# A change to a kernel

A Trainium2 kernel in Tile for eight cores. Each change is traced through the code before it is run; then its result is given, and at the end why.

## The inputs

From the reference program:

~~~python
kernel_name = 'mk_early_fusion_d1_tok_img1024_r4_6f1664'
~~~

The reference program's inputs, by name, type and shape, before any split over the cores:

~~~text
x: bfloat16 [16, 512, 256, 4]
txt: bfloat16 [16, 128, 256]
L0_tok_weight: bfloat16 [256, 4]
L0_tok_weighted_sum: bfloat16 [256, 256]
L0_attn_Wq: bfloat16 [256, 256]
L0_attn_bq: bfloat16 [256]
L0_attn_Wk: bfloat16 [256, 256]
L0_attn_bk: bfloat16 [256]
L0_attn_Wv: bfloat16 [256, 256]
L0_attn_bv: bfloat16 [256]
L0_attn_Wo: bfloat16 [256, 256]
L0_attn_bo: bfloat16 [256]
L0_ffn_sim_matrix: bfloat16 [256, 16]
L0_ffn_gates: bfloat16 [16]
L0_ffn_q_proj: bfloat16 [16, 256, 128]
L0_ffn_k_proj: bfloat16 [16, 256, 128]
L0_ffn_v_proj: bfloat16 [16, 256, 128]
L0_ffn_o_proj: bfloat16 [16, 128, 256]
~~~

## The kernel

This version passes the check below. Lines that stand in the diff are not repeated here, as marked.

~~~python
import numpy as np
from concourse import bass, mybir
from concourse.libnrt import PhysicalAddress, get_dma_mask_from_physical, logical_to_physical_core_id
from concourse.masks import make_identity
ACT = mybir.ActivationFunctionType
OP = mybir.AluOpType
AX = mybir.AxisListType
F32 = mybir.dt.float32
BF = mybir.dt.bfloat16
CORES = ("core_a", "core_b", "hbm")
NB = 2
NT = 5
P = 128
def input_shard_spec():
    return {"x": (CORES, None, None, None), "txt": (CORES, None, None)}
def kernel(tc, ins, outs):
    nc = tc.nc
    out = outs[0]
    x, txt = ins["x"], ins["txt"]
    recv = nc.dram_tensor("recv", [8 * NB, NT * P, 256], BF)
    wdr = nc.dram_tensor("wdr", [NB * NT, 16 * P], BF)
# ... lines 22 to 28 stand in the diff
            return pp.tile([P, 2, 512], F32, tag="s", name="s")
        def acc():
            return pp.tile([P, 512], F32, tag="acc", name="acc", bufs=1)
        def mbank():
            return pp.tile([P, 512], F32, tag="m", name="m", bufs=2)
        def tbank(shape, dt=BF):
            return pp.tile(shape, dt, tag="t", name="t", bufs=1)
        xs = {(b, t): two_k(f"x{b}{t}") for b in range(NB) for t in range(4)}
        txts = cp.tile([P, NB, 256], BF, name="txts")
        stage = four_k("stage")
        ws_n = stage[:, 0:512].rearrange("p (h i) -> p h i", h=2)
        wbc = stage[:, 512:1536]
        wnat = four_k("wnat")
        wn = {n: wnat[:, 512 * i:512 * i + 512].rearrange("p (h i) -> p h i", h=2) for i, n in enumerate("qkvo")}
        def load_x(b, t):
            nc.sync.dma_start(out=xs[b, t][:], in_=x[b, t * P:(t + 1) * P, :, :].rearrange("p i d -> p (i d)"))
        def load_w(n):
            nc.scalar.dma_start(out=wn[n], in_=ins[f"L0_attn_W{n}"][:, :].rearrange("(h p) i -> p h i", p=P))
        ident = cp.tile([P, P], BF, name="ident")
        make_identity(nc, ident[:])
        nc.sync.dma_start(out=ws_n, in_=ins["L0_tok_weighted_sum"][:, :].rearrange("(h p) i -> p h i", p=P))
        nc.scalar.dma_start(out=wbc, in_=ins["L0_tok_weight"][:, :].rearrange("o d -> (o d)").partition_broadcast(P))
        load_x(0, 0)
        load_w("o")
        load_x(0, 1)
        bv = cp.tile([P, 2], BF, name="bv")
        nc.scalar.dma_start(out=bv[:], in_=ins["L0_attn_bv"][:].rearrange("(h p) -> p h", p=P))
        bo = cp.tile([P, 256], BF, name="bo")
        nc.scalar.dma_start(out=bo[:], in_=ins["L0_attn_bo"][:].partition_broadcast(P))
        load_x(0, 2)
        nc.scalar.dma_start(out=txts[:], in_=txt[:, :, :].rearrange("b p c -> p b c"))
        load_x(0, 3)
        for n in "qkv":
            load_w(n)
        brow = wp.tile([P, 8, P], BF, name="brow", tag="xw", bufs=5)[0:1, :, :].rearrange("p a c -> p (a c)").rearrange("p (n h d) -> p n h d", n=2, d=32)
        nc.vector.memset(brow[:, 0, :, :], 0.0)
        nc.vector.memset(brow[:, 1, :, :], 1.0)
        for n in range(2):
            nc.sync.dma_start(out=brow[:, n, :, 0:16], in_=ins["L0_attn_b" + "qk"[n]][:].rearrange("(o h d) -> o h d", o=1, d=16))
        for t in range(4):
            load_x(1, t)
        sim = cp.tile([P, 2, 16], BF, name="sim")
        nc.sync.dma_start(out=sim[:], in_=ins["L0_ffn_sim_matrix"][:, :].rearrange("(p h) e -> p h e", p=P))
        gt = cp.tile([P, 16], BF, name="gt")
        nc.sync.dma_start(out=gt[:], in_=ins["L0_ffn_gates"][:].partition_broadcast(P))
        wq, wk, wv = (cp.tile([P, 16, 2, 128], BF, name=f"moe_{n}") for n in "qkv")
        wo = cp.tile([P, 16, 256], BF, name="moe_o")
        for n, w in (("q", wq), ("k", wk), ("v", wv)):
            nc.sync.dma_start(out=w[:], in_=ins[f"L0_ffn_{n}_proj"][:, :, :].rearrange("e (p h) c -> p e h c", p=P))
        nc.sync.dma_start(out=wo[:], in_=ins["L0_ffn_o_proj"][:, :, :].rearrange("e h c -> h e c"))
        onesf = cp.tile([P, P], F32, name="onesf")
        nc.vector.memset(onesf[:], 1.0)
        mj = cp.tile([P, 4], F32, name="mj")
        nc.vector.memset(mj[:], 0.0)
        for j in range(4):
            nc.vector.memset(mj[32 * j:32 * j + 32, j:j + 1], 1.0)
        mhalf = cp.tile([P, 16], F32, name="mhalf")
        nc.gpsimd.memset(mhalf[:], -0.5)
# ... lines 87 to 96 stand in the diff
                for oh in range(2):
                    nc.tensor.transpose(ps[:, ch, oh, :], src[:, oh, ch * P:(ch + 1) * P], ident[:])
            eng(dst_view, ps)
        wc = four_k("wc")[:].rearrange("p (a d o) -> p a d o", a=2, d=4)
        wsT = cp.tile([P, 2, 256], BF, name="wsT")
        transposed(ws_n, wsT, lambda d, ps: nc.vector.tensor_copy(d[:], ps[:].rearrange("p a b c -> p a (b c)")))
        wbv = wbc.rearrange("p (o d) -> p d o", d=4)
        for ih in range(2):
            for d in range(4):
# ... lines 106 to 112 stand in the diff
        b2 = cp.tile([P, 256], F32, name="b2")
        simf = cp.tile([P, 2, 16], F32, name="simf")
        sn = cp.tile([P, 2, 16], BF, name="sn")
        snn = cp.tile([P, 16], F32, name="snn")
        sig = cp.tile([P, 16], F32, name="sig")
        hb = cp.tile([P, NB, NT, 256], F32, name="hb")
        xn1T = cp.tile([P, NB, 2, NT * P], BF, name="xn1T")
# ... lines 120 to 139 stand in the diff
            nc.vector.tensor_scalar(va[:, 0:1], mv[:, 1:2], 1e-5, None, op0=OP.add)
            if norm:
                nc.vector.tensor_scalar(va[:, 1:2], mv[:, 1:2], 256.0, 1e-36, op0=OP.mult, op1=OP.max)
# ... lines 143 to 155 stand in the diff
            n = 1
            for d in rhs.shape[1:]:
                n *= d
            nc.tensor.matmul(out_, lhsT=lhsT, rhs=rhs, start=start, stop=stop)
            now[0] += max(n, 64) / 1950.0 + 0.003
        def tp(out_, in_):
            nc.tensor.transpose(out_, in_, ident[:])
            now[0] += P / 1950.0 + 0.003
        def take(tag):
            free[tag].sort()
            return free[tag].pop(0)
        def give(tag, after=0.0, n=1):
            free[tag] += [now[0] + after] * n
        def on_act(cost):
            act[0] = max(act[0], now[0] + 0.25) + cost
            return act[0] - now[0]
        def on_dve(cost, start=0.2):
            dve[0] = max(dve[0], now[0] + start) + cost
            return dve[0] - now[0] + 0.1
        def ready_at(w):
            t = 0.0
            for item in w:
                if isinstance(item, float):
                    t = max(t, item)
                elif isinstance(item, tuple) or item == "prep":
                    if item not in done:
                        return None
                    t = max(t, done[item])
                else:
                    if not free[item]:
                        return None
                    t = max(t, min(free[item]))
            return t
        def run(procs):
            procs = [[g, ()] for g in procs]
            while procs:
                best, first = None, None
                for p in procs:
                    t = ready_at(p[1])
                    if t is None:
                        continue
                    if t <= now[0]:
                        best = p
                        break
                    if first is None or t < first:
                        first = t
                if best is None:
                    assert first is not None, [p[1] for p in procs]
                    now[0] = first
                    continue
                try:
                    best[1] = tuple(next(best[0]))
                except StopIteration:
                    procs.remove(best)
        def after(us):
            return now[0] + us
        def prep():
            for n, dst in (("o", woT), ("q", wqkT[0]), ("k", wqkT[1]), ("v", wvT)):
                yield ["m"]
                take("m")
                ps = mbank()[:].bitcast(BF)[:, 0:512].rearrange("p (a b c) -> p a b c", a=2, b=2)
                for ch in range(2):
                    for oh in range(2):
                        tp(ps[:, ch, oh, :], wn[n][:, oh, ch * P:(ch + 1) * P])
                for ch in range(2):
                    if n in "qk":
                        nc.scalar.copy(dst[:, ch, :, 0:16], ps[:, ch, :, :].rearrange("p a (h d) -> p (a h) d", d=16))
                    else:
                        nc.scalar.copy(dst[:, ch, :], ps[:, ch, :, :].rearrange("p a c -> p (a c)"))
                give("m", on_act(0.5))
                if n == "o":
                    yield ["acc", act[0] + 0.1]
                    take("acc")
                    ps = acc()
                    for ch in range(2):
                        mm(ps[:, 0:256], bv[:, ch:ch + 1].to_broadcast([P, P]), woT[:, ch, :], ch == 0, ch == 1)
                    nc.vector.tensor_add(b2[:], ps[:, 0:256], bo[:])
                    done[("b2",)] = now[0]
                    give("acc", on_dve(0.35))
                    yield ["acc"]
                    take("acc")
                    ps = acc()
                    for n in range(2):
                        for g in range(4):
                            mm(ps[:, 4 * n + g:4 * n + g + 1], brow[0:1, n, 4 * g:4 * g + 4, :].rearrange("p a c -> p (a c)"),
                               brow[0:1, 1, 0, 31:32], True, True)
                    nc.vector.tensor_copy(bqkf[:].rearrange("p a b -> p (a b)"), ps[:, 0:8])
                    give("acc", on_dve(0.1))
            done["prep"] = after(on_act(0.0))
        def prep_router():
            nc.vector.tensor_mul(simf[:], sim[:], sim[:])
            yield ["acc"]
            take("acc")
            ps = acc()
            for ch in range(2):
                mm(ps[:, 0:16], onesf[:], simf[:, ch, :], ch == 0, ch == 1)
            nc.vector.tensor_scalar(snn[:], ps[:, 0:16], 1e-24, None, op0=OP.max)
            give("acc", on_dve(0.1))
            nc.gpsimd.tensor_tensor(snn[:], snn[:], mhalf[:], op=OP.pow)
            nc.vector.tensor_mul(sn[:], sim[:], snn[:].unsqueeze(1).to_broadcast([P, 2, 16]))
            nc.scalar.activation(sig[:], gt[:], ACT.Tanh, scale=0.5)
            nc.vector.tensor_scalar(sig[:], sig[:], 0.5, 0.5, op0=OP.mult, op1=OP.add)
            done[("router",)] = after(4.0)
        def tok(b, t):
            if t < 4:
                tag = "t" if b else "s"
                yield [tag]
                take(tag)
                pt = tbank([P, 8, P])[:] if b else pp.tile([P, 2048], BF, tag="s", name="sx")[:, 0:1024].rearrange("p (a c) -> p a c", a=8)
                xv = xs[b, t][:].rearrange("p (h i d) -> p h d i", h=2, d=4)
                for ih in range(2):
                    for d in range(4):
                        tp(pt[:, ih * 4 + d, :], xv[:, ih, d, :])
                xT = wp.tile([P, 8, P], BF, name="xT", tag="xw", bufs=5)
                nc.scalar.copy(xT[:, 0:4, :], pt[:, 0:4, :])
                nc.vector.tensor_copy(xT[:, 4:8, :], pt[:, 4:8, :])
                lat = max(on_act(0.5), on_dve(0.35))
                give(tag, lat)
                give("pT")
                yield ["m", after(lat), ("b2",)]
                take("m")
                ph = mbank()
                for k in range(8):
                    mm(ph[:, 0:256], xT[:, k, :], wc[:, k // 4, k % 4, :], k == 0, k == 7)
                h = ph[:, 0:256]
            else:
                yield [("b2",)]
                h = txts[:, b, :]
            xn = wp.tile([P, 256], BF, name="xn1", bufs=4)
            norm_tile(h, xn[:])
            on_dve(0.5)
            dve[0] += 0.5
            lat = on_dve(0.5) + 0.4
            nc.vector.tensor_add(hb[:, b, t, :], h, b2[:])
            if t < 4:
                give("m", on_dve(0.35))
            yield ["t", after(lat)]
            take("t")
            pt = tbank([P, 2, P])
            for ch in range(2):
                tp(pt[:, ch, :], xn[:, ch * P:(ch + 1) * P])
            nc.scalar.copy(xn1T[:, b, :, t * P:(t + 1) * P], pt[:])
            lat = on_act(0.3)
            give("t", lat)
            done["tok", b, t] = after(lat)
            if b == 1 and all(("tok", b, i) in done for i in range(NT)):
                give("wb")
        def qkv(b):
            yield ["prep"] + [("tok", b, t) for t in range(NT)]
            for n in range(2):
                for g in range(4):
                    yield ["s"]
                    take("s")
                    ps = bank2()
                    pf = ps[:].rearrange("p a c -> p (a c)")
                    for lo, hi in ((0, 512), (512, 640)):
                        for ch in range(2):
# ... lines 313 to 322 stand in the diff
                ps = mbank()
                for ch in range(2):
# ... lines 325 to 400 stand in the diff
            for h in range(16):
                for kt in range(t + 1):
                    mm(pv[:, h, :], pT[b, t, h // 8, kt][:, h // 4 % 2, h % 4, :], v[:, b, kt, h, :], kt == 0, kt == t)
# ... lines 404 to 413 stand in the diff
            yield [after(lat), "t"]
            take("t")
# ... lines 416 to 422 stand in the diff
            yield [after(lat), "acc"]
            take("acc")
# ... lines 425 to 434 stand in the diff
            pt = tbank([P, 2, P])
# ... lines 436 to 442 stand in the diff
            yield [after(lat), "acc", ("router",)]
            take("acc")
# ... lines 445 to 476 stand in the diff
            take("t")
# ... lines 478 to 492 stand in the diff
                xT = xT2[b, t]
# ... lines 494 to 501 stand in the diff
                    ps = mbank()
                    for i in range(32):
                        if i % 8 == 0 and i:
                            yield []
                        a, m = wt[:, i // 2, i % 2, :], xw[i // 8][:, i // 2 % 4, i % 2, :]
                        if n == 2:
                            a, m = m, a
                        mm(ps[:, 0:P], a, m, i == 0, i == 31)
# ... lines 510 to 516 stand in the diff
            take("s")
            ps = bank2()
            pf = ps[:].rearrange("p a c -> p (a c)")
            for lo, hi in ((0, 512), (512, 640)):
                mm(pf[:, lo:hi], fq[:, b, t * P:(t + 1) * P], fk[:, b, lo:hi], True, True)
            m = wp.tile([P, 1], F32, name="fm")
            nc.vector.tensor_reduce(m[:], pf[:, 0:640], axis=AX.X, op=OP.max)
            nc.vector.tensor_scalar(m[:], m[:], -sc, None, op0=OP.mult)
            pr = wp.tile([P, 640], BF, name="pr")
            rsum = wp.tile([P, 1], F32, name="rsum", bufs=4)
            nc.scalar.activation(pr[:], pf[:, 0:640], ACT.Exp, scale=sc, bias=m[:], accum_out=rsum[:])
            nc.vector.reciprocal(rsum[:], rsum[:])
            lat = on_dve(0.8) + 0.9
            give("s", lat)
            yield [after(lat + 0.1), "t"]
            take("t")
            pt = tbank([P, NT, P])
            for kt in range(NT):
                tp(pt[:, kt, :], pr[:, kt * P:(kt + 1) * P])
            fpT = wp.tile([P, NT, P], BF, name="fpT")
            nc.scalar.copy(fpT[:], pt[:])
            give("t", 1.1)
            yield [after(1.2), "acc"]
            take("acc")
            po = acc()
            for kt in range(NT):
                mm(po[:, 0:P], fv[:, b, kt, :], fpT[:, kt, :], kt == 0, kt == NT - 1)
# ... lines 544 to 562 stand in the diff
        def routes(arm, r):
            base = arm.logical - arm.logical % 8
            dst = logical_to_physical_core_id(base, arm.node_id_4)
            mask = get_dma_mask_from_physical(logical_to_physical_core_id(base + r, arm.node_id_4), dst)
            return [i for i in range(16) if mask >> i & 1][:4], PhysicalAddress.from_phys(dst, node_id=arm.node_id_4)
        def send(c, s, b, t0, t1):
            for arm in tc.SwitchCoreId([mybir.EngineType.Pool], n=128):
                r = arm.logical % 8
                if r:
                    eng, pa = routes(arm, r)
                    c.remote_dma(recv[r * NB + b, t0 * P:t1 * P, :].rearrange("(t p) c -> p t c", p=P),
                                 outs_sb[:, b, t0:t1, :], remote_sem=c.sems[s], pid=pa.pnc, routing_id=pa.rid,
                                 dma_engine_mask=sum(1 << i for i in eng))
                elif s == 0:
                    c.wait_entry_barrier(synchronizes=[recv[:, :, :]])
        def collect(c, pieces):
            for arm in tc.SwitchCoreId([mybir.EngineType.Pool, mybir.EngineType.SP], n=128):
                for s, b, t0, t1 in pieces if arm.logical % 8 == 0 else ():
                    c.wait_inc(c.sems[s], sum(len(routes(arm, r)[0]) for r in range(1, 8)), acquire=[recv[:, :, :]])
                    tok = slice(t0 * P, t1 * P)
                    nc.sync.dma_start(out=out[:, :, :].rearrange("(r b) t c -> r b t c", b=NB)[1:8, b, tok, :],
                                      in_=recv[:, :, :].rearrange("(r b) t c -> r b t c", b=NB)[1:8, b, tok, :])
        def sends(c, s_, b, t0, t1):
            yield [("out", b, t) for t in range(t0, t1)]
            send(c, s_, b, t0, t1)
            done["sent", s_] = after(6.0)
        def collects(c, pieces):
            yield [("sent", p[0]) for p in pieces]
            collect(c, pieces)
        with tc.collective(replica_groups=[list(range(8))], sems=5, shared_outs=[recv[:, :, :]]) as c:
            with tc.manual_schedule(engines={mybir.EngineType.PE}):
# ... lines 594 to 600 stand in the diff
            collect(c, [(t, 1, 0 if t == 1 else t, t + 1) for t in range(1, NT)])
~~~

## The check

Each version is built for the chip and then run in the instruction-level simulator with its race detector on. The run must end, and the outputs must be finite and agree with the reference within bounds. A version can fail by a data race, a semaphore race, a deadlock, NaN or inf, wrong values, a read of memory that it has not written, or a refusal by the build. The simulator fills memory that was never written with NaN and refuses most reads of bytes that still belong to an earlier tile. Tile gives a tile its slot at its first write; tiles of one tag take their slots in the order in which the code first writes them, while other ready work may be reordered; a deadlock over slots is found when the kernel is built.

## Change 1, to the kernel above

~~~diff
--- before.py
+++ after.py
@@ -22,7 +22,7 @@
     with tc.sbuf_pool(name="const", bufs=1) as cp, tc.sbuf_pool(name="work", bufs=2) as wp, \
             tc.psum_pool(name="ps", bufs=2) as pp:
         def two_k(name):
-            return wp.tile([P, 1024], BF, name=name, tag="pT", bufs=16)
+            return wp.tile([P, 1024], BF, name=name, tag="pT", bufs=13)
         def four_k(name):
             return wp.tile([P, 2048], BF, name=name, tag="wb", bufs=7)
         def bank2():
@@ -87,10 +87,10 @@
         io16 = cp.tile([P, 16], F32, name="io16")
         nc.gpsimd.iota(io16[:], pattern=[[1, 16]], base=0, channel_multiplier=0, allow_small_or_imprecise_dtypes=True)
         warm = pp.tile([P, 512], F32, tag="acc", name="warm", bufs=1)
-        wsrc = cp.tile([P, 512], BF, name="wsrc")
-        nc.vector.memset(wsrc[:], 0.0)
+        wsrc = two_k("wsrc")
+        nc.vector.memset(wsrc[:, 0:512], 0.0)
         for _ in range(16):
-            nc.tensor.matmul(warm[:], lhsT=wsrc[:, 0:P], rhs=wsrc[:], start=True, stop=True)
+            nc.tensor.matmul(warm[:], lhsT=wsrc[:, 0:P], rhs=wsrc[:, 0:512], start=True, stop=True)
         def transposed(src, dst_view, eng):
             ps = tbank([P, 2, 2, P])
             for ch in range(2):
@@ -106,7 +106,7 @@
                 nc.vector.tensor_mul(wc[:, ih, d, :], wsT[:, ih, :], wbv[:, d, :])
         wqkT = [cp.tile([P, 2, 16, 32], BF, name=f"w{n}T") for n in "qk"]
         for w in wqkT:
-            nc.gpsimd.memset(w[:], 0.0)
+            nc.vector.memset(w[:, :, :, 16:32], 0.0)
         wvT = cp.tile([P, 2, 256], BF, name="wvT")
         woT = cp.tile([P, 2, 256], BF, name="woT")
         bqkf = cp.tile([P, 2, 4], F32, name="bqkf")
@@ -120,20 +120,26 @@
         qkT = cp.tile([P, NB, 2, 4, NT * P], BF, name="qkT")
         qT, kT = (qkT[:, :, n, :, :] for n in range(2))
         v = cp.tile([P, NB, NT, 16, 17], BF, name="v")
-        nc.gpsimd.memset(v[:], 1.0)
+        nc.gpsimd.memset(v[:, :, :, :, 16:17], 1.0)
         neg = cp.tile([P, P], F32, name="neg")
         nc.gpsimd.memset(neg[:], 0.0)
         nc.gpsimd.affine_select(out=neg[:], in_=neg[:], compare_op=OP.is_ge, fill=-1e30, base=0, pattern=[[-1, P]], channel_multiplier=1)
-        ab = cp.tile([P, 2, NB, 4], F32, name="ab")
+        h2 = cp.tile([P, NB, NT, 256], F32, name="h2")
+        sums = cp.tile([P, NB, NT, 16], F32, name="sums")
         fq = cp.tile([P, NB, NT * P], BF, name="fq")
         fk = cp.tile([P, NB, NT * P], BF, name="fk")
         fv = cp.tile([P, NB, NT, P], BF, name="fv")
         outs_sb = cp.tile([P, NB, NT, 256], BF, name="outs_sb")
+        redoing = [False]
+        def wt_(shape, dt, name, bufs=2):
+            if redoing[0]:
+                return wp.tile(shape, dt, name=name + "_r", bufs=1)
+            return wp.tile(shape, dt, name=name, bufs=bufs)
         def norm_tile(src, dst, norm=False):
-            st = wp.tile([P, 6], F32, name="st", bufs=4)
-            mv = wp.tile([P, 2], F32, name="mv", bufs=4)
-            va = wp.tile([P, 2], F32, name="va", bufs=4)
-            rs = wp.tile([P, 2], F32, name="rs", bufs=4)
+            st = wt_([P, 6], F32, name="st", bufs=4)
+            mv = wt_([P, 2], F32, name="mv", bufs=4)
+            va = wt_([P, 2], F32, name="va", bufs=4)
+            rs = wt_([P, 2], F32, name="rs", bufs=4)
             nc.vector.bn_stats(st[:], src)
             nc.vector.bn_aggr(mv[:], st[:])
             n = 1 + norm
@@ -143,13 +149,13 @@
             nc.gpsimd.tensor_tensor(rs[:, 0:n], va[:, 0:n], mhalf[:, 0:n], op=OP.pow)
             nc.vector.tensor_scalar(dst, src, mv[:, 0:1], rs[:, 0:1], op0=OP.subtract, op1=OP.mult)
             if norm:
-                rn = wp.tile([P, 1], F32, name="rn", bufs=4)
+                rn = wt_([P, 1], F32, name="rn", bufs=4)
                 nc.vector.tensor_scalar(rn[:], rs[:, 1:2], va[:, 0:1], rs[:, 0:1], op0=OP.mult, op1=OP.mult)
                 nc.vector.tensor_scalar(rn[:], rn[:], 1e12, None, op0=OP.min)
                 return rn
         now = [0.0]
         done = {}
-        free = {"s": [0.0, 0.0], "acc": [0.0], "t": [0.0], "m": [0.0, 0.0], "pT": [0.0] * 8, "wb": [0.0] * 4}
+        free = {"s": [0.0, 0.0], "acc": [0.0], "t": [0.0], "m": [0.0, 0.0], "pT": [0.0] * 5, "wb": [0.0] * 4}
         act = [0.0]
         dve = [0.0]
         def mm(out_, lhsT, rhs, start, stop):
@@ -313,10 +319,8 @@
                             mm(pf[:, lo:hi], wqkT[n][:, ch, 4 * g:4 * g + 4, :].rearrange("p a c -> p (a c)"), xn1T[:, b, ch, lo:hi], ch == 0, ch == 1)
                     dst = (qT, kT)[n][:, b, g, :]
                     nc.scalar.activation(dst, pf[:, 0:640], ACT.Identity, bias=bqkf[:, n, g:g + 1])
-                    nc.vector.tensor_reduce(ab[:, n, b, g:g + 1], dst, axis=AX.X, op=OP.max, apply_absolute_value=True)
                     lat = on_act(0.7)
                     give("s", lat)
-                    on_dve(0.75, lat)
             for t in range(NT):
                 yield ["m"]
                 take("m")
@@ -325,76 +329,94 @@
                     mm(ps[:, 0:256], xn1T[:, b, ch, t * P:(t + 1) * P], wvT[:, ch, :], ch == 0, ch == 1)
                 nc.vector.tensor_copy(v[:, b, t, :, 0:16], ps[:, 0:256].rearrange("p (h d) -> p h d", d=16))
                 give("m", on_dve(0.35))
-            nc.vector.tensor_mul(ab[:, 0, b, :], ab[:, 0, b, :], ab[:, 1, b, :])
-            hd = wp.tile([P, 4, 4], F32, name="hd")
-            nc.vector.tensor_mul(hd[:], ab[:, 0, b, :].unsqueeze(2).to_broadcast([P, 4, 4]), mj[:].unsqueeze(1).to_broadcast([P, 4, 4]))
-            yield [after(on_dve(0.2)), "acc"]
+            done["q", b] = after(0.8)
+        def true_max(b):
+            for qt in range(NT):
+                nk = (qt + 1) * P
+                mx = wp.tile([P, 4, 4, 32], BF, name="mx", bufs=1)
+                nc.vector.memset(mx[:], 0.0)
+                for h in range(16):
+                    g, j = h // 4, h % 4
+                    qh = wp.tile([P, P], BF, name="qh")
+                    nc.vector.tensor_scalar(qh[:], qT[:, b, g, qt * P:nk], mj[:, j:j + 1], None, op0=OP.mult)
+                    ps = bank2()
+                    pf = ps[:].rearrange("p a c -> p (a c)")
+                    for lo, hi in ((0, min(nk, 512)), (512, nk)):
+                        if lo < hi:
+                            nc.tensor.matmul(pf[:, lo:hi], lhsT=qh[:], rhs=kT[:, b, g, lo:hi], start=True, stop=True)
+                    nc.vector.tensor_add(pf[:, nk - P:nk], pf[:, nk - P:nk], neg[:])
+                    nc.vector.tensor_reduce(mx[:, g, j, 16:17], pf[:, 0:nk], axis=AX.X, op=OP.max, negate=True)
+                pt = tbank([P, 4, P])
+                for g in range(4):
+                    nc.tensor.transpose(pt[:, g, :], mx[:, g, :, :].rearrange("p a c -> p (a c)"), ident[:])
+                nc.vector.tensor_add(qT[:, b, :, qt * P:nk], qT[:, b, :, qt * P:nk], pt[:])
+        def checked(b):
+            yield [("sum", b, t) for t in range(NT)] + ["acc"]
             take("acc")
             ps = acc()
-            mm(ps[:, 0:16], onesf[:], hd[:].rearrange("p a b -> p (a b)"), True, True)
-            bd = wp.tile([P, 1], F32, name="bd")
-            nc.vector.tensor_reduce(bd[:], ps[:, 0:16], axis=AX.X, op=OP.max)
+            mn = wp.tile([P, 2], F32, name="mn")
+            ok = wp.tile([P, 1], F32, name="ok")
+            sm = sums[:, b, :, :].rearrange("p t h -> p (t h)")
+            nc.vector.tensor_reduce(mn[:, 0:1], sm, axis=AX.X, op=OP.max)
+            nc.vector.tensor_reduce(mn[:, 1:2], sm, axis=AX.X, op=OP.min)
+            nc.vector.tensor_scalar(ok[:], mn[:, 0:1], 1e30, None, op0=OP.is_lt)
+            nc.vector.scalar_tensor_tensor(ok[:], in0=mn[:, 1:2], scalar=1e-30, in1=ok[:], op0=OP.is_gt, op1=OP.mult)
+            mm(ps[:, 0:1], onesf[:], ok[:], True, True)
             fl = wp.tile([P, 1], mybir.dt.int32, name="fl")
-            nc.vector.tensor_scalar(fl[:], bd[:], 300.0, None, op0=OP.is_le)
-            lat = on_dve(0.2)
-            give("acc", lat)
-            yield [after(lat + 0.3)]
-            fix(b, fl)
-            done["q", b] = after(0.3)
-        def fix(b, fl):
-            safe = nc.values_load(fl[0:1, 0:1], engines=[mybir.EngineType.PE, mybir.EngineType.DVE], min_val=0, max_val=1)
+            nc.vector.tensor_scalar(fl[:], ps[:, 0:1], P - 0.5, None, op0=OP.is_gt)
+            give("acc", 2.0)
+            yield [after(2.0), ("proj", b), "acc"]
+            safe = nc.values_load(fl[0:1, 0:1], min_val=0, max_val=1)
             with tc.If(safe < 1):
-                for qt in range(NT):
-                    nk = (qt + 1) * P
-                    mx = wp.tile([P, 4, 4, 32], BF, name="mx", bufs=1)
-                    nc.vector.memset(mx[:], 0.0)
-                    for h in range(16):
-                        g, j = h // 4, h % 4
-                        qh = wp.tile([P, P], BF, name="qh")
-                        nc.vector.tensor_scalar(qh[:], qT[:, b, g, qt * P:nk], mj[:, j:j + 1], None, op0=OP.mult)
-                        ps = bank2()
-                        pf = ps[:].rearrange("p a c -> p (a c)")
-                        for lo, hi in ((0, min(nk, 512)), (512, nk)):
-                            if lo < hi:
-                                nc.tensor.matmul(pf[:, lo:hi], lhsT=qh[:], rhs=kT[:, b, g, lo:hi], start=True, stop=True)
-                        nc.vector.tensor_add(pf[:, nk - P:nk], pf[:, nk - P:nk], neg[:])
-                        nc.vector.tensor_reduce(mx[:, g, j, 16:17], pf[:, 0:nk], axis=AX.X, op=OP.max, negate=True)
-                    pt = tbank([P, 4, P])
-                    for g in range(4):
-                        nc.tensor.transpose(pt[:, g, :], mx[:, g, :, :].rearrange("p a c -> p (a c)"), ident[:])
-                    nc.vector.tensor_add(qT[:, b, :, qt * P:nk], qT[:, b, :, qt * P:nk], pt[:])
+                keep = now[0], act[0], dve[0], dict(free), dict(done)
+                now[0] = act[0] = dve[0] = 0.0
+                free.update({"s": [0.0, 0.0], "acc": [0.0], "t": [0.0], "m": [0.0, 0.0], "pT": [0.0] * 5, "wb": [0.0] * NT})
+                for k in [k for k in done if len(k) > 2 and k[1] == b and k[0] in ("exp", "w", "sum")]:
+                    del done[k]
+                redoing[0] = True
+                true_max(b)
+                run([scores(b)] + [chain(b, t) for t in range(NT)])
+                run([moe(b)])
+                redoing[0] = False
+                now[0], act[0], dve[0], old, olddone = keep
+                free.update(old)
+                done.clear()
+                done.update(olddone)
+            done["moe", b] = after(0.3)
         pT = {}
         def scores(b):
             yield [("q", b)]
             for qt in range(NT):
-                qz = wp.tile([P, 4, 4, P], BF, name="qz", bufs=3)
+                qz = wp.tile([P, 4, 4, P], BF, name="qz", bufs=2)
                 for j in range(4):
-                    eng = nc.vector
-                    eng.tensor_scalar(qz[:, :, j, :], qT[:, b, :, qt * P:(qt + 1) * P], mj[:, j:j + 1], None, op0=OP.mult)
-                lat = on_dve(0.85)
+                    nc.vector.tensor_scalar(qz[:, :, j, :], qT[:, b, :, qt * P:(qt + 1) * P], mj[:, j:j + 1], None, op0=OP.mult)
+                lat = on_dve(1.1)
                 if qt == 0:
                     yield [after(lat)]
-                for kt in reversed(range(qt + 1)):
-                    for gp in range(2):
-                        yield ["s", "pT"]
-                        take("s")
-                        take("pT")
-                        ps = bank2()
-                        for gg in range(2):
-                            g = 2 * gp + gg
-                            mm(ps[:, gg, :], kT[:, b, g, kt * P:(kt + 1) * P], qz[:, g, :, :].rearrange("p j q -> p (j q)"), True, True)
-                        dst = two_k("pT")[:]
-                        pT[b, qt, gp, kt] = dst.rearrange("p (g j q) -> p g j q", g=2, j=4)
-                        nc.scalar.activation(dst, ps[:].rearrange("p a c -> p (a c)"), ACT.Exp, scale=0.25)
-                        if kt == qt:
-                            nc.gpsimd.affine_select(out=dst, in_=dst, compare_op=OP.is_ge, fill=0.0, base=0,
-                                                    pattern=[[0, 8], [1, P]], channel_multiplier=-1)
-                        give("s", on_act(0.91) + 0.1)
-                done["exp", b, qt] = act[0] + (1.3 if qt == 0 else 0.2)
+                units = [(kt, gp) for kt in reversed(range(qt + 1)) for gp in range(2)]
+                if redoing[0]:
+                    units.sort(key=lambda u: u[1])
+                for kt, gp in units:
+                    yield ["s", "pT"]
+                    take("s")
+                    take("pT")
+                    ps = bank2()
+                    for gg in range(2):
+                        g = 2 * gp + gg
+                        mm(ps[:, gg, :], kT[:, b, g, kt * P:(kt + 1) * P], qz[:, g, :, :].rearrange("p j q -> p (j q)"), True, True)
+                    dst = (wp.tile([P, 1024], BF, name="pTr", tag="xw", bufs=5) if redoing[0] else two_k("pT"))[:]
+                    pT[b, qt, gp, kt] = dst.rearrange("p (g j q) -> p g j q", g=2, j=4)
+                    nc.scalar.activation(dst, ps[:].rearrange("p a c -> p (a c)"), ACT.Exp, scale=0.25)
+                    if kt == qt:
+                        nc.gpsimd.affine_select(out=dst, in_=dst, compare_op=OP.is_ge, fill=0.0, base=0,
+                                                pattern=[[0, 8], [1, P]], channel_multiplier=-1)
+                    give("s", on_act(0.91) + 0.1)
+                    if kt == (qt if redoing[0] and qt == 0 else 0):
+                        done["exp", b, qt, gp] = act[0] + (1.3 if qt == 0 else 0.2)
         wb = {}
         xT2 = {}
         def chain(b, t):
-            yield [("exp", b, t), "acc"]
+            yield [("exp", b, t, 0), "acc"]
             take("acc")
             po = acc()
             pv = po[:, 0:272].rearrange("p (h d) -> p h d", d=17)
@@ -404,10 +426,12 @@
                 if h % 8 == 7:
                     give("pT", 0.1, t + 1)
                 if h % 4 == 3 and h < 15:
-                    yield []
-            rc = wp.tile([P, 16, 1], F32, name="rc")
+                    yield [("exp", b, t, 1)] if h == 7 else []
+            rc = wt_([P, 16, 1], F32, name="rc")
             nc.vector.reciprocal(rc[:], pv[:, :, 16:17])
-            at = wp.tile([P, 256], BF, name="at")
+            nc.vector.tensor_copy(sums[:, b, t, :].unsqueeze(2), pv[:, :, 16:17])
+            done["sum", b, t] = after(0.8)
+            at = wt_([P, 256], BF, name="at")
             nc.vector.tensor_mul(at[:].rearrange("p (h d) -> p h d", d=16), pv[:, :, 0:16], rc[:].to_broadcast([P, 16, 16]))
             lat = on_dve(0.5)
             give("acc", lat)
@@ -416,7 +440,7 @@
             pt = tbank([P, 2, P])
             for ch in range(2):
                 tp(pt[:, ch, :], at[:, ch * P:(ch + 1) * P])
-            aT = wp.tile([P, 2, P], BF, name="aT")
+            aT = wt_([P, 2, P], BF, name="aT")
             nc.vector.tensor_copy(aT[:], pt[:])
             lat = on_dve(0.2)
             give("t", lat)
@@ -425,10 +449,10 @@
             ph = acc()
             for ch in range(2):
                 mm(ph[:, 0:256], aT[:, ch, :], woT[:, ch, :], ch == 0, ch == 1)
-            nc.vector.tensor_add(hb[:, b, t, :], ph[:, 0:256], hb[:, b, t, :])
+            nc.vector.tensor_add(h2[:, b, t, :], ph[:, 0:256], hb[:, b, t, :])
             give("acc", on_dve(0.35))
-            xn = wp.tile([P, 256], BF, name="xn2")
-            n2 = norm_tile(hb[:, b, t, :], xn[:], norm=True)
+            xn = wt_([P, 256], BF, name="xn2")
+            n2 = norm_tile(h2[:, b, t, :], xn[:], norm=True)
             on_dve(0.6)
             yield [after(on_dve(0.6, 2.0)), "t"]
             take("t")
@@ -436,7 +460,7 @@
             xv = xn[:].rearrange("p (c h) -> p h c", h=2)
             for ch in range(2):
                 tp(pt[:, ch, :], xv[:, ch, :])
-            xT = xT2[b, t] = wp.tile([P, 2, P], BF, name="xn2T", bufs=10)
+            xT = xT2[b, t] = xT2[b, t] if redoing[0] else wp.tile([P, 2, P], BF, name="xn2T", bufs=10)
             nc.vector.tensor_copy(xT[:], pt[:])
             lat = on_dve(0.2)
             give("t", lat)
@@ -445,32 +469,32 @@
             pl = acc()
             for ch in range(2):
                 mm(pl[:, 0:16], xT[:, ch, :], sn[:, ch, :], ch == 0, ch == 1)
-            lg = wp.tile([P, 16], F32, name="lg")
+            lg = wt_([P, 16], F32, name="lg")
             nc.vector.scalar_tensor_tensor(lg[:], in0=pl[:, 0:16], scalar=n2[:], in1=sig[:], op0=OP.mult, op1=OP.subtract)
             give("acc", on_dve(0.15))
-            m8 = wp.tile([P, 8], F32, name="m8")
-            i8 = wp.tile([P, 8], mybir.dt.uint32, name="i8")
+            m8 = wt_([P, 8], F32, name="m8")
+            i8 = wt_([P, 8], mybir.dt.uint32, name="i8")
             nc.vector.max_with_indices(m8[:], i8[:], lg[:])
-            ie = wp.tile([P, 2], F32, name="ie")
+            ie = wt_([P, 2], F32, name="ie")
             nc.vector.tensor_copy(ie[:], i8[:, 0:2])
-            fb = wp.tile([P, 16], F32, name="fb")
-            f2 = wp.tile([P, 16], F32, name="f2")
+            fb = wt_([P, 16], F32, name="fb")
+            f2 = wt_([P, 16], F32, name="f2")
             nc.vector.tensor_scalar(f2[:], io16[:], ie[:, 1:2], None, op0=OP.is_equal)
             nc.vector.scalar_tensor_tensor(fb[:], in0=io16[:], scalar=ie[:, 0:1], in1=f2[:], op0=OP.is_equal, op1=OP.add)
-            ia = wp.tile([P, 1], F32, name="ia")
+            ia = wt_([P, 1], F32, name="ia")
             nc.vector.tensor_scalar(ia[:], m8[:, 0:1], 0.0, None, op0=OP.is_le)
-            mk = wp.tile([P, 16], F32, name="mk")
+            mk = wt_([P, 16], F32, name="mk")
             nc.vector.tensor_scalar(mk[:], lg[:], 0.0, None, op0=OP.is_gt)
             nc.vector.scalar_tensor_tensor(mk[:], in0=fb[:], scalar=ia[:], in1=mk[:], op0=OP.mult, op1=OP.add)
-            gm = wp.tile([P, 1], F32, name="gm")
+            gm = wt_([P, 1], F32, name="gm")
             nc.vector.tensor_scalar(gm[:], m8[:, 0:1], 0.0, -1.0, op0=OP.max, op1=OP.mult)
             nc.vector.tensor_scalar(lg[:], lg[:], 0.0, None, op0=OP.max)
             nc.scalar.activation(lg[:], lg[:], ACT.Exp, bias=gm[:])
-            ws = wp.tile([P, 1], F32, name="ws")
-            we = wp.tile([P, 16], F32, name="we")
+            ws = wt_([P, 1], F32, name="ws")
+            we = wt_([P, 16], F32, name="we")
             nc.vector.scalar_tensor_tensor(we[:], in0=lg[:], scalar=1.0, in1=mk[:], op0=OP.mult, op1=OP.mult, accum_out=ws[:])
             nc.vector.reciprocal(ws[:], ws[:])
-            wbf = wp.tile([P, 16], BF, name="wbf")
+            wbf = wt_([P, 16], BF, name="wbf", bufs=10)
             nc.vector.tensor_scalar(wbf[:], we[:], ws[:], None, op0=OP.mult)
             on_dve(1.0)
             yield [after(on_dve(0.3, 2.8) + 0.3), "t", "wb"]
@@ -478,15 +502,17 @@
             take("wb")
             pw = tbank([16, P])
             tp(pw[:], wbf[:])
-            wt = wp.tile([16, P], BF, name="wt")
+            wt = wt_([16, P], BF, name="wt")
             nc.vector.tensor_copy(wt[:], pw[:])
             give("t", on_dve(0.15))
             i = b * NT + t
             nc.sync.dma_start(out=wdr[i, :].rearrange("(e t) -> e t", e=16), in_=wt[:])
-            w = wb[b, t] = four_k("wb")[:].rearrange("p (e t) -> p e t", e=16)
+            w = wb[b, t] = wb[b, t] if redoing[0] else four_k("wb")[:].rearrange("p (e t) -> p e t", e=16)
             nc.sync.dma_start(out=w.rearrange("p e t -> p (e t)"), in_=wdr[i, :].partition_broadcast(P))
             done["w", b, t] = after(8.5)
         def moe(b):
+            if b and not redoing[0]:
+                yield [("moe", 0)]
             for t in range(NT):
                 yield [("w", b, t)]
                 w = wb[b, t]
@@ -494,8 +520,8 @@
                 xw = []
                 for i in range(4):
                     xw.append(wp.tile([P, 4, 2, P], BF, name="xw", bufs=5))
-                    nc.vector.tensor_mul(xw[i][:], xT[:].unsqueeze(1).to_broadcast([P, 4, 2, P]), w[:, 4 * i:4 * i + 4, :].unsqueeze(2).to_broadcast([P, 4, 2, P]))
-                yield [after(on_dve(2.4))]
+                    (nc.gpsimd if i == 3 else nc.vector).tensor_mul(xw[i][:], xT[:].unsqueeze(1).to_broadcast([P, 4, 2, P]), w[:, 4 * i:4 * i + 4, :].unsqueeze(2).to_broadcast([P, 4, 2, P]))
+                yield [after(on_dve(1.8))]
                 for n, wt in enumerate((wq, wk, wv)):
                     yield ["m"]
                     take("m")
@@ -510,7 +536,7 @@
                     dst = fv[:, b, t, :] if n == 2 else (fq, fk)[n][:, b, t * P:(t + 1) * P]
                     nc.scalar.copy(dst, ps[:, 0:P])
                     give("m", 0.6)
-            done["moe", b] = after(0.6)
+            done["proj", b] = after(0.6)
         sc = float(1.0 / np.sqrt(128.0))
         def ffn(b, t):
             yield [("moe", b), "s"]
@@ -544,19 +570,20 @@
             oT = wp.tile([P, P], BF, name="oT")
             nc.scalar.copy(oT[:], po[:, 0:P])
             give("acc", 0.6)
-            ow = wp.tile([P, 16, P], BF, name="ow", bufs=2)
+            ow = []
             for i in range(2):
-                (nc.gpsimd if i else nc.vector).tensor_mul(ow[:, 8 * i:8 * i + 8, :], oT[:].unsqueeze(1).to_broadcast([P, 8, P]), wb[b, t][:, 8 * i:8 * i + 8, :])
+                ow.append(wp.tile([P, 8, P], BF, name="ow", bufs=3))
+                (nc.gpsimd if i else nc.vector).tensor_mul(ow[i][:], oT[:].unsqueeze(1).to_broadcast([P, 8, P]), wb[b, t][:, 8 * i:8 * i + 8, :])
             give("wb", 2.0)
             on_dve(0.6, 0.6)
             yield [after(2.0), "m"]
             take("m")
             pe = mbank()
             for e in range(16):
-                mm(pe[:, 0:256], ow[:, e, :], wo[:, e, :], e == 0, e == 15)
+                mm(pe[:, 0:256], ow[e // 8][:, e % 8, :], wo[:, e, :], e == 0, e == 15)
                 if e % 4 == 3 and e < 15:
                     yield []
-            nc.vector.scalar_tensor_tensor(outs_sb[:, b, t, :], in0=pe[:, 0:256], scalar=rsum[:], in1=hb[:, b, t, :], op0=OP.mult, op1=OP.add)
+            nc.vector.scalar_tensor_tensor(outs_sb[:, b, t, :], in0=pe[:, 0:256], scalar=rsum[:], in1=h2[:, b, t, :], op0=OP.mult, op1=OP.add)
             give("m", 0.8)
             nc.sync.dma_start(out=out[b, t * P:(t + 1) * P, :], in_=outs_sb[:, b, t, :])
             done["out", b, t] = now[0]
@@ -594,7 +621,7 @@
                 procs = [tok(0, t) for t in (0, 1, 2, 3, 4)] + [prep(), qkv(0), scores(0)]
                 procs += [tok(1, t) for t in range(NT)] + [qkv(1), prep_router(), scores(1)]
                 procs += [chain(b, t) for b in range(NB) for t in range(NT)]
-                procs += [moe(0)] + [ffn(0, t) for t in range(NT)] + [sends(c, 0, 0, 0, NT), moe(1), collects(c, [(0, 0, 0, NT)])]
+                procs += [checked(0), moe(0)] + [ffn(0, t) for t in range(NT)] + [sends(c, 0, 0, 0, NT), checked(1), moe(1), collects(c, [(0, 0, 0, NT)])]
                 procs += [ffn(1, t) for t in range(NT)]
                 procs += [sends(c, t, 1, 0 if t == 1 else t, t + 1) for t in range(1, NT)]
                 run(procs)
~~~

### Trace

1. Hunks in order.
   - `two_k` goes from 16 to 13 slots; `wsrc` moves from the const pool into tag `pT`, with columns 0:512 written and read.
   - The `wqkT` and `v` memsets shrink to columns 16:32 and 16:17.
   - `ab` goes; `h2` and `sums` arrive; `wt_` gives `_r` tiles with one buffer while redoing.
   - `free["pT"]` goes from 8 to 5.
   - `qkv` loses its bound test; `true_max` and `checked` redo a batch inside `tc.If`.
   - `scores` gets 2 `qz` slots and a per-`gp` `exp` mark; `chain` waits on it and copies the sums.
   - `moe` puts the fourth `xw` product on gpsimd and marks `proj`; `ow` becomes two half tiles over 3 slots.
   - The residual is read from `h2`; `checked(0)` and `checked(1)` join `procs`.

2. Are all bytes of `wqkT` and `v` still written? In `prep`, `nc.scalar.copy(dst[:, ch, :, 0:16], ...)` fills 0:16 for both `ch`, and the vector memset fills 16:32. In `qkv`, `v[:, b, t, :, 0:16]` is written for all five t, and column 16 by the gpsimd memset. `wsrc` is written over 0:512 and read over 0:P and 0:512. Covered.

3. Does the `pT` count agree? The `load_x` calls fill 8 slots and `wsrc` takes the ninth, leaving 4 of 13, while the model says 5. The warm matmuls are the first on PE and wait only on the memset, so `wsrc` releases before any score tile needs the fifth slot. Each of the eight `tok` calls with t < 4 gives one: 5 + 8 = 13. The count holds.

4. Space in bytes per partition, 32-byte padding assumed.
   - Const: the three MoE weights 24576, `wo` 8192, `qkT` 20480, `hb` 10240, `h2` 10240, `v` 5440, `xn1T` 5120, `outs_sb` 5120, `wqkT` 4096, `fq`/`fk`/`fv` 7680, `sums` 640, the rest 7552; total 109376.
   - Work: `pT` 26624, `wb` 28672, `xw` 10240, `qz` 8192, `ow` 6144, `xn2T` 5120, `pr` and `fpT` 5120, `_r` tiles about 2560, the remainder about 10176; total about 102848.
   - Sum about 212224. The Trainium skill puts trn2 at about 208 KiB usable, 212992 bytes. Growth over the old version is about 256: `h2` and the new tiles against three `pT`, one `qz`, 2 KiB of `ow` and 1 KiB of `wsrc`. It fits, with less than 1 KiB over.
   - PSUM is unchanged: 4 + 1 + 2 + 1 = 8 banks.

5. Can `scores` and `chain` block each other? First trip, qt = 0: units (0,0), (0,1); `exp,b,0,0` is set at the first. Middle, qt = 2: six units, marks at the last two. Last, qt = 4: ten units; gp 0 is marked at the ninth. Suppose b = 1 inputs hold 4 slots, leaving 9: the ninth unit fits, `chain(b,4)` starts, and `give("pT", 0.1, t + 1)` at h = 7 comes before its wait on `exp,b,4,1`. Five slots return and unit ten proceeds. `scores(0)` stands ahead of `scores(1)` in `procs`, so it gets them. The held `acc` is not needed by `scores`. No cycle.

6. Do two `qz` slots suffice? A generator writes its next `qz` only after all matmuls of its previous one are emitted, so each batch holds one live tile. Likely enough.

7. Does `ow` over 3 slots jam? The n-th half needs half n−3 released. For ffn t+1, half 1 needs half 0 of ffn t, read by the e = 0..7 matmuls of ffn t. Those are emitted about 2 us after `po`, ahead of anything on PE that depends on ffn t+1's half 1. `oT` with 2 buffers makes `po` of t+2 depend, through `acc`, on `ow` of t−1, hence on PE work of t−2. That comes earlier. Clear.

8. `checked`: does every operand have a writer? `sums` is written by each `chain` from `pv[:, :, 16:17]`, and `("sum", b, t)` for all t precedes the read. `ok` is 1 per partition; the ones matmul gives 128, and `is_gt` 127.5 yields 1 in `fl`. The in-place `scalar_tensor_tensor` has both SBUF inputs starting at partition 0, which meets the skill's same-quadrant rule for VectorE. The added gpsimd `xw` product touches SBUF only, as the skill demands of GpSimd.

9. Does the `tc.If` body ask for slots held outside? `yield [after(2.0), ("proj", b), "acc"]` means no chain holds `acc`. `ffn(0,t)` holds `m` across `yield []`, yet such a process is always ready and stands before `checked(1)`, so it finishes first. `moe(1)` is held by `("moe", 0)`, so `xw` is not in use by it during the first redo. `ffn(b,t)` waits for `("moe", b)`, set after the If, so the `wb`, `xT2` and `h2` rewritten there have no consumer between.

10. Inside the redo: five `pTr` tiles on `xw`, five virtual slots, units sorted by `gp`. For qt = 4, gp 0 takes all five, the chain frees five at h = 7, gp 1 takes them. `_r` tiles have one buffer: could the write of `at_r` for chain 2 precede the transpose of chain 0 on PE? Chains are spaced by 2(t+1) exps near 0.9 us each, while the transpose follows within about 1 us and stands earlier in the list. No cycle. The `keep` tuple restores `free` and `done`; the lists in `free` were replaced, not changed. Stale times such as `done["q", b]` only push `now` forward.

11. Does the first pass give wrong values now that the bound test is gone? `hb` is no longer overwritten, so a redo starts from intact inputs, and sums beyond 1e30 or under 1e-30 trigger it. For modest scores the If is not taken and the softmax is unshifted, as it was before for safe bounds. The fan-out of wb: five virtual slots serve batch 0, and batch 1 waits for `give("wb", 2.0)`; `wbf` with 10 buffers lets those chains wait without holding others.

12. Weighing: no certain fault was found. The riskiest new access is the redo's slot use inside `tc.If`, closed by the `acc`/`proj` yield and the order of `procs`; next is the SBUF total, under the limit by less than 1 KiB. The forecast is that the version passes.

Verdict before the run: it passes the check (chance of passing: 73 in 100).

### Result

The version passed the check.

## Why change 1 passed

A near version deadlocked:

~~~text
concourse.bass_interp.DeadlockException: Deadlock detected!
Tile xw_3875 (needed by I-3876, InstTensorTensor from kernel.py::522) is waiting for a slot of tag 'xw' (without tag= or offset=, a tile's tag is its name) of pool 'work' (bufs=5); all of that tag's slots are held by pTr_3786, pTr_3829, pTr_3834, xw_3871, xw_3873.
If the tiles on a line above must be live at the same time, raise bufs= for their tag or give some of them another tag.
Core 0, ins I-3878, InstTensorTensor from kernel.py::522 deadlocked waiting for instruction I-3876, InstTensorTensor from kernel.py::522 to start in instruction I-3878
[cut]
~~~

From that version to this one:

~~~diff
--- before.py
+++ after.py
@@ -376,5 +376,6 @@
                 redoing[0] = True
                 true_max(b)
-                run([scores(b)] + [chain(b, t) for t in range(NT)] + [moe(b)])
+                run([scores(b)] + [chain(b, t) for t in range(NT)])
+                run([moe(b)])
                 redoing[0] = False
                 now[0], act[0], dve[0], old, olddone = keep
~~~

The break could most easily come at tag `xw`, five slots, inside the redo. There `scores` writes its exponentials to `wp.tile([P, 1024], BF, name="pTr", tag="xw", bufs=5)`, while `moe` holds four `xw` tiles of the same tag at once through all of a token tile's projections.

Near version: `run([scores(b)] + [chain(b, t) for t in range(NT)] + [moe(b)])`. There `moe` starts once `("w", b, 0)` is done, when later query tiles still own `pTr` slots. The message shows exactly that: the slots are held by three `pTr` and by `xw_3871` and `xw_3873`, and `xw_3875` waits. The vector product into it waits for a slot. Likely the `pTr` tiles cannot be released because the chain work that reads them needs PE work queued behind; the message does not name that link.

Here `run([scores(b)] + [chain(b, t) for t in range(NT)])` returns only after every generator has ended, so the last `chain` has emitted its reads of every `pTr` tile before `run([moe(b)])` writes the first `xw`. No `xw` write then stands ahead, in program order, of a read that frees a `pTr` slot. The rule comes from the code and the message.

On a chip. No chip run of this version is shown, and a pass in the simulator leaves that open.

The trace in hindsight. No step caught the deciding point: the redo's `xw` tag is shared by `pTr` and `moe`'s own tiles. Step 9 looks only at the outer `moe(1)` ("`xw` is not in use by it"), and step 10 counts five `pTr` without the redo's own `moe(b)`, which the separate `run([moe(b)])` keeps apart. Step 12 names the redo's slots but closes them with "the `acc`/`proj` yield and the order of `procs`", not that line.



The pass settles the space doubt of step 4.

To carry over. When a tile is given another tile's tag and the tag has too few slots for both generators' live tiles, check that one generator's tiles are all read in program order before the other generator writes its first, including inside a rarely taken branch.
